# Ordering of the two heads' score matmuls that share a PSUM bank in the causal attention of a macaron block

A Trainium2 kernel in raw Bass, reviewed for correctness before it was run.

## The reference

~~~python
import numpy as np
import jax
import jax.numpy as jnp
def _softmax(x, axis=-1):
    return jax.nn.softmax(x, axis=axis)
def _gelu(x):
    return jax.nn.gelu(x, approximate=True)
def _silu(x):
    return jax.nn.silu(x)
def _sigmoid(x):
    return jax.nn.sigmoid(x)
def _layernorm(x, axis=-1, eps=1e-05):
    m = jnp.mean(x, axis=axis, keepdims=True)
    v = jnp.var(x, axis=axis, keepdims=True)
    return (x - m) / jnp.sqrt(v + eps)
def _scatter_add(tgt, idx, src, axis=0):
    return tgt.at[idx].add(src)
def _segment_sum(src, seg, n):
    return jax.ops.segment_sum(src, seg, n)
kernel_name = 'mk_macaron_d1_jaxref_r8_93d57e'
def setup_inputs(seed: int=0):
    np.random.seed(seed)
    _w = jnp.asarray
    def _L0_attn_setup():
        import jax, jax.numpy as jnp
        import numpy as np
        B, L, IN_DIM = (4, 256, 128)
        H, D = (16, 64)
        OUT_DIM = 128
        key = jax.random.key(seed)
        k1, k2, k3 = jax.random.split(key, 3)
        inputs = jax.random.normal(k1, (B, L, IN_DIM), dtype=jnp.float32)
        W_qkv = jax.random.normal(k2, (IN_DIM, 3 * H * D), dtype=jnp.float32) * IN_DIM ** (-0.5)
        W_out = jax.random.normal(k3, (H * D, OUT_DIM), dtype=jnp.float32) * (H * D) ** (-0.5)
        return {'inputs': inputs, 'W_qkv': W_qkv, 'W_out': W_out}
    _L0_attn_in = _L0_attn_setup()
    def _L0_ffn_setup():
        import jax, jax.numpy as jnp
        import numpy as np
        E, K = (8, 4)
        B, S, D = (4, 128, 128)
        H = D * 2 * 4 // 3
        def _swiglu(u, w1, w2, w3):
            h = jnp.einsum('...d,hd->...h', u, w1)
            v = jnp.einsum('...d,hd->...h', u, w2)
            return jnp.einsum('...h,dh->...d', jax.nn.sigmoid(h) * h * v, w3)
        key = jax.random.key(seed)
        ks = jax.random.split(key, 9)
        std = 0.02
        return {'x': jax.random.normal(ks[0], (B, S, D), jnp.float32), 'Wg': jax.random.normal(ks[1], (E, D), jnp.float32) * std, 'routing_bias': jnp.zeros((E,), jnp.float32), 'W1': jax.random.normal(ks[2], (E, H, D), jnp.float32) * std, 'W2': jax.random.normal(ks[3], (E, H, D), jnp.float32) * std, 'W3': jax.random.normal(ks[4], (E, D, H), jnp.float32) * std, 'Ws1': jax.random.normal(ks[5], (H, D), jnp.float32) * std, 'Ws2': jax.random.normal(ks[6], (H, D), jnp.float32) * std, 'Ws3': jax.random.normal(ks[7], (D, H), jnp.float32) * std}
    _L0_ffn_in = _L0_ffn_setup()
    _d = {'L0_attn_inputs': _L0_attn_in['inputs'], 'L0_attn_W_qkv': _L0_attn_in['W_qkv'], 'L0_attn_W_out': _L0_attn_in['W_out'], 'L0_ffn_Wg': _L0_ffn_in['Wg'], 'L0_ffn_routing_bias': _L0_ffn_in['routing_bias'], 'L0_ffn_W1': _L0_ffn_in['W1'], 'L0_ffn_W2': _L0_ffn_in['W2'], 'L0_ffn_W3': _L0_ffn_in['W3'], 'L0_ffn_Ws1': _L0_ffn_in['Ws1'], 'L0_ffn_Ws2': _L0_ffn_in['Ws2'], 'L0_ffn_Ws3': _L0_ffn_in['Ws3']}
    _x0 = _d['L0_attn_inputs']
    _d['L0_attn_inputs'] = jax.random.normal(jax.random.fold_in(jax.random.key(seed), 1), (4, 512, 128), dtype=_x0.dtype)
    del _x0
    return _d
def reference(L0_attn_inputs, L0_attn_W_qkv, L0_attn_W_out, L0_ffn_Wg, L0_ffn_routing_bias, L0_ffn_W1, L0_ffn_W2, L0_ffn_W3, L0_ffn_Ws1, L0_ffn_Ws2, L0_ffn_Ws3):
    def _L0_attn_ref(inputs, W_qkv, W_out):
        import jax, jax.numpy as jnp
        import numpy as np
        B, L, IN_DIM = (4, 256, 128)
        H, D = (16, 64)
        OUT_DIM = 128
        b, l, _ = inputs.shape
        qkv = inputs @ W_qkv
        q, k, v = jnp.split(qkv, 3, axis=-1)
        q = q.reshape(b, l, H, D)
        k = k.reshape(b, l, H, D)
        v = v.reshape(b, l, H, D)
        score = jnp.einsum('bihd,bjhd->bijh', q, k) / D ** 0.5
        mask = jnp.tril(jnp.ones((l, l), dtype=score.dtype))[None, :, :, None]
        masked_score = score * mask + 1e+30 * (mask - 1.0)
        wmat = jax.nn.softmax(masked_score, axis=2)
        out = jnp.einsum('bijh,bjhd->bihd', wmat, v).reshape(b, l, H * D)
        return out @ W_out
    def _L0_ffn_ref(x, Wg, routing_bias, W1, W2, W3, Ws1, Ws2, Ws3):
        import jax, jax.numpy as jnp
        import numpy as np
        E, K = (8, 4)
        B, S, D = (4, 128, 128)
        H = D * 2 * 4 // 3
        def _swiglu(u, w1, w2, w3):
            h = jnp.einsum('...d,hd->...h', u, w1)
            v = jnp.einsum('...d,hd->...h', u, w2)
            return jnp.einsum('...h,dh->...d', jax.nn.sigmoid(h) * h * v, w3)
        gate = jnp.einsum('bsd,ed->bse', x, Wg) + routing_bias
        _, top_idx = jax.lax.top_k(gate, K)
        mask = jax.nn.one_hot(top_idx, E, dtype=gate.dtype).sum(-2)
        masked_gate = jnp.where(mask > 0, gate, -jnp.inf)
        probs = jax.nn.softmax(masked_gate, axis=-1)
        weights = probs * mask
        out = _swiglu(x, Ws1, Ws2, Ws3)
        h1 = jnp.einsum('bsd,ehd->ebsh', x, W1)
        h2 = jnp.einsum('bsd,ehd->ebsh', x, W2)
        eo = jnp.einsum('ebsh,edh->ebsd', jax.nn.sigmoid(h1) * h1 * h2, W3)
        out = out + jnp.einsum('ebsd,bse->bsd', eo, weights)
        return out
    x = L0_attn_inputs
    x = x + 0.5 * _L0_ffn_ref(_layernorm(x, axis=-1), L0_ffn_Wg, L0_ffn_routing_bias, L0_ffn_W1, L0_ffn_W2, L0_ffn_W3, L0_ffn_Ws1, L0_ffn_Ws2, L0_ffn_Ws3)
    x = x + _L0_attn_ref(_layernorm(x, axis=-1), L0_attn_W_qkv, L0_attn_W_out)
    x = x + 0.5 * _L0_ffn_ref(_layernorm(x, axis=-1), L0_ffn_Wg, L0_ffn_routing_bias, L0_ffn_W1, L0_ffn_W2, L0_ffn_W3, L0_ffn_Ws1, L0_ffn_Ws2, L0_ffn_Ws3)
    return x
_drawn_inputs = setup_inputs
def setup_inputs(seed=0):
    import zlib
    import numpy as np
    out = dict(_drawn_inputs(seed))
    spreads = {'L0_ffn_routing_bias': (0.0, 0.8)}
    factors = {'L0_ffn_Wg': 8.0,
     'L0_ffn_W1': 8.0,
     'L0_ffn_W2': 8.0,
     'L0_ffn_W3': 8.0,
     'L0_ffn_Ws1': 6.105,
     'L0_ffn_Ws2': 6.013,
     'L0_ffn_Ws3': 6.045}
    for name, (base, spread) in spreads.items():
        noise = np.random.default_rng([zlib.crc32(name.encode()), seed]).standard_normal(out[name].shape)
        drawn = base * np.exp(spread * noise) if base else spread * noise
        out[name] = jnp.asarray(drawn.astype(out[name].dtype))
    for name, factor in factors.items():
        out[name] = (out[name] * factor).astype(out[name].dtype)
    return out
~~~

## The kernel before

This version failed with a data race:

~~~text
PsumBankConflict: PSUM bank conflict (core 0): PE WRITE(bank0) and the earlier PE WRITE(bank0) both use PSUM bank 0, partitions 0-31, and nothing orders them: the earlier instruction is PE instruction #713 and engine PE is only synchronized with PE instructions through #674. PSUM collision: two Tensor Engine matmuls from different row tiles (stationary operands at SBUF partitions 0 and 64, tiling mode 64x128) write the same PSUM bank quadrant (partitions 0-127 and 0-127) without ordering. The PE array runs different row tiles of one tiling mode concurrently; on trn2 this is NRT error 1004 (PSUM_COLLISION) at 4 or more fp32 columns per matmul and silently wrong sums at 1-2 columns. Order the two with a semaphore wait, or put them on different banks. (neuron-cc's scheduler fences such pairs, in a pass concourse does not run; Tile serializes the accesses to each PSUM bank.)
Prior Instruction I-2257 :  PE Matmult out=[dt.float32@bank0_set:[[512, 128], [1, 256]]] in=[dt.float32r@kh0_set:[[512, 64], [1, 256]], dt.float32r@ql0_set+128:[[512, 64], [1, 128]]] start_tensor_calc=False stop_tensor_calc=False tile_size=(64, 128) tile_position=(0, 0) 
Current Instruction I-2259 :  PE Matmult out=[dt.float32@bank0_set+256:[[512, 128], [1, 256]]] in=[dt.float32r@kh0_set+32768:[[512, 64], [1, 256]], dt.float32r@qh0_set+32896:[[512, 64], [1, 128]]] start_tensor_calc=True stop_tensor_calc=False tile_size=(64, 128) tile_position=(64, 0) 
~~~

~~~python
from contextlib import ExitStack
import concourse.bass as bass
from concourse import mybir
F32 = mybir.dt.float32
F32R = mybir.dt.float32r
F16 = mybir.dt.float16
BF16 = mybir.dt.bfloat16
U32 = mybir.dt.uint32
ALU = mybir.AluOpType
ACT = mybir.ActivationFunctionType
AX = mybir.AxisListType
P = 128
LN_EPS = 1e-5
TOP_K = 4
MASKED = -8e30
P_SCALE = 4096.0
class Signal:
    def __init__(self, sem):
        self.sem, self.value = sem, 0
class Queue:
    def __init__(self):
        self.steps, self.passed = [], {}
    def wait(self, *tokens):
        for signal, value in tokens:
            if self.passed.get(signal, 0) < value:
                self.passed[signal] = value
                self.steps.append(lambda eng, s=signal.sem, v=value: eng.wait_ge(s, v))
    def do(self, issue, signal=None, by=1):
        if signal is None:
            self.steps.append(issue)
            return None
        self.steps.append(lambda eng: issue(eng).then_inc(signal.sem, by))
        signal.value += by
        return signal, signal.value
    def play(self, eng):
        for step in self.steps:
            step(eng)
class Buffer:
    def __init__(self, tensor):
        self.t, self.free, self.ready = tensor, [], []
class Ring:
    def __init__(self, buffers):
        self.buffers, self.taken = buffers, 0
    def take(self):
        self.taken += 1
        return self.buffers[(self.taken - 1) % len(self.buffers)]
def macaron(nc, x, w_qkv, w_out, w_gate, routing_bias, w1, w2, w3, ws1, ws2, ws3, out, weight_scratch):
    B, L, D = x.shape
    E, HID, _ = w1.shape
    NE = E + 1
    NT = L // P
    INNER = w_out.shape[0]
    HEAD = 64
    PAIRS = INNER // P
    TILES = [(j * P, min(P, HID - j * P)) for j in range((HID + P - 1) // P)]
    NJ = len(TILES)
    assert D == P and L == 512 and NJ == 3 and 2 * HEAD == P
    with ExitStack() as ctx:
        def sb(name, shape, dt=F32):
            return ctx.enter_context(nc.sbuf_tensor(name, shape, dt))
        def bank(name):
            return Buffer(ctx.enter_context(nc.psum_tensor(name, [P, 512], F32)))
        def signal(name):
            return Signal(ctx.enter_context(nc.semaphore(name)))
        w1h, w1l = sb("w1h", [P, NE, HID], F32R), sb("w1l", [P, NE, HID], F32R)
        w2h, w2l = sb("w2h", [P, NE, HID], F32R), sb("w2l", [P, NE, HID], F32R)
        w3h, w3l = sb("w3h", [P, NE, NJ, D], F32R), sb("w3l", [P, NE, NJ, D], F32R)
        wqkvh, wqkvl = sb("wqkvh", [P, 3 * INNER], F32R), sb("wqkvl", [P, 3 * INNER], F32R)
        woh, wol = sb("woh", [P, PAIRS, D], F32R), sb("wol", [P, PAIRS, D], F32R)
        wgh, wgl = sb("wgh", [P, E], F32R), sb("wgl", [P, E], F32R)
        ident = sb("ident", [P, P])
        ident_b = sb("ident_b", [P, P], BF16)
        causal = sb("causal", [P, P], BF16)
        earlier = sb("earlier", [P, E, E])
        neg_half = sb("neg_half", [P, NT])
        bias_b = sb("bias_b", [P, E])
        v_max = sb("v_max", [P, 1])
        v_top = sb("v_top", [P, 1])
        v_pow = sb("v_pow", [P, 1])
        v_inv = sb("v_inv", [P, 1])
        v_scale = sb("v_scale", [P, 1])
        pv_scale = sb("pv_scale", [P, 1])
        xs = sb("xs", [P, B * NT, D])
        xs_ready = [[] for _ in range(B)]
        xn = Buffer(sb("xn", [P, NT, D]))
        stats = sb("stats", [P, NT, 6])
        moments = sb("moments", [P, NT, 2])
        var_eps = sb("var_eps", [P, NT])
        rstd = sb("rstd", [P, NT])
        xnT = Ring([(Buffer(sb(f"xnTh{i}", [P, L], F32R)), Buffer(sb(f"xnTl{i}", [P, L], F32R))) for i in range(2)])
        gate = sb("gate", [P, NT, E])
        top = sb("top", [P, NT])
        beats, ties = [xn.t[:, :, :].rearrange("p t d -> p (t d)")[:, k * NT * E * E:(k + 1) * NT * E * E]
                       .rearrange("p (t i j) -> p t i j", t=NT, i=E) for k in range(2)]
        rank = sb("rank", [P, NT, E])
        shifted = sb("shifted", [P, NT, E])
        expo = sb("expo", [P, NT, E])
        chosen = sb("chosen", [P, NT, E])
        total = sb("total", [P, NT])
        inv_total = sb("inv_total", [P, NT])
        route = Buffer(sb("route", [P, NT, E]))
        routeT = Buffer(sb("routeT", [NT * E, P]))
        wide = Ring([Buffer(sb(f"wide{i}", [P, NT, P])) for i in range(2)])
        silu = Ring([Buffer(sb(f"silu{i}", [P, L])) for i in range(2)])
        glu = Ring([Buffer(sb(f"glu{i}", [P, L])) for i in range(2)])
        gluh = Ring([Buffer(sb(f"gluh{i}", [P, L], F32R)) for i in range(3)])
        glul = Ring([Buffer(sb(f"glul{i}", [P, L], F32R)) for i in range(3)])
        acc = Buffer(sb("acc", [P, L]))
        part = Buffer(sb("part", [P, L]))
        qk = [[Buffer(sb(f"{n}{i}", [P, L], F32R)) for n in ("qh", "ql", "kh", "kl")] for i in range(2)]
        vh, vl = Buffer(sb("vh", [P, NT, INNER], F16)), Buffer(sb("vl", [P, NT, INNER], F16))
        probs = Ring([Buffer(sb(f"probs{i}", [P, 512])) for i in range(3)])
        pTh = Ring([Buffer(sb(f"pTh{i}", [P, 512], F16)) for i in range(3)])
        pTl = Ring([Buffer(sb(f"pTl{i}", [P, 512], F16)) for i in range(3)])
        neg_max = sb("neg_max", [P, 2, NT, 2])
        row_sum = sb("row_sum", [P, 2, NT, 2])
        scaled_sum = sb("scaled_sum", [P, 2, NT, 2])
        inv_sum = sb("inv_sum", [P, 2, NT, 2])
        attn = Buffer(sb("attn", [P, NT, P]))
        aTh, aTl = Buffer(sb("aTh", [P, L], F32R)), Buffer(sb("aTl", [P, L], F32R))
        raw12 = [vh.t[:, :, :].rearrange("p t n -> p (t n)")[:, i * 1536:(i + 1) * 1536].bitcast(F32)
                 .rearrange("p (w j d) -> p w j d", w=2, j=3) for i in range(2)]
        raw3 = [vl.t[:, :, :].rearrange("p t n -> p (t n)")[:, i * 1024:i * 1024 + 2 * HID].bitcast(F32)
                for i in range(2)]
        raw_w = [probs.buffers[i].t[:, :] for i in range(2)]
        banks = Ring([bank(f"bank{i}") for i in range(4)])
        down_bank, y_bank = bank("down_bank"), bank("y_bank")
        o_banks = [bank("o_bank0"), bank("o_bank1")]
        x_in = [signal(f"x_in{b}") for b in range(B)]
        small_in = signal("small_in")
        raw_in = [signal(f"raw_in{i}") for i in range(2)]
        raw_w_in = [signal(f"raw_w_in{i}") for i in range(2)]
        route_stored = signal("route_stored")
        wide_in = [signal(f"wide_in{i}") for i in range(2)]
        stored = signal("stored")
        consts_made = signal("consts_made")
        pool_split = signal("pool_split")
        pool_small = signal("pool_small")
        turned = signal("turned")
        hidden_done = signal("hidden_done")
        down_done = signal("down_done")
        gate_done = signal("gate_done")
        qk_done = signal("qk_done")
        v_done = signal("v_done")
        scores_done = signal("scores_done")
        pv_done = signal("pv_done")
        y_done = signal("y_done")
        act_high = signal("act_high")
        act_silu = signal("act_silu")
        act_exp = signal("act_exp")
        act_copy = signal("act_copy")
        dve_low = signal("dve_low")
        dve_glu = signal("dve_glu")
        dve_acc = signal("dve_acc")
        dve_small = signal("dve_small")
        dve_max = signal("dve_max")
        SP, POOL, PE, ACTQ, DVE = Queue(), Queue(), Queue(), Queue(), Queue()
        def f32(ap):
            return ap.bitcast(F32)
        chunk_of = lambda t, b: t[b].rearrange("(t p) d -> p t d", p=P)
        x_tok = [SP.do(lambda e, b=b: e.dma_start(xs[:, b * NT:(b + 1) * NT, :], chunk_of(x, b)), x_in[b], 16)
                 for b in range(1)]
        wg_raw = attn.t[0:E, 0, :]
        SP.do(lambda e: e.dma_start(wg_raw, w_gate), small_in, 16)
        small_tok = SP.do(lambda e: e.dma_start(bias_b[:, :], routing_bias.rearrange("(a n) -> a n", a=1)
                                                .broadcast_to([P, E])), small_in, 16)
        raw_free = [[], []]
        raw_ready = {}
        def load_expert(n):
            i = n % 2
            SP.wait(*raw_free[i])
            srcs = [ws1, ws2] if n == 0 else [w1[n - 1], w2[n - 1]]
            for k, src in enumerate(srcs):
                SP.do(lambda e, k=k, src=src: e.dma_start(
                    raw12[i][:, k, 0:2, :], src[0:2 * P, :].rearrange("(j p) d -> p j d", p=P)), raw_in[i], 16)
                SP.do(lambda e, k=k, src=src: e.dma_start(raw12[i][0:HID - 2 * P, k, 2, :], src[2 * P:HID, :]),
                      raw_in[i], 16)
            raw_ready[n] = SP.do(lambda e: e.dma_start(raw3[i], ws3 if n == 0 else w3[n - 1]), raw_in[i], 16)
        raw_w_free = [[], []]
        wide_weights = [(w_qkv[:, c * 512:(c + 1) * 512], wqkvh[:, c * 512:(c + 1) * 512],
                         wqkvl[:, c * 512:(c + 1) * 512]) for c in range(3 * INNER // 512)]
        wide_weights += [(w_out.rearrange("(k p) d -> p k d", p=P)[:, 4 * c:4 * c + 4, :],
                          woh[:, 4 * c:4 * c + 4, :], wol[:, 4 * c:4 * c + 4, :]) for c in range(PAIRS // 4)]
        attn_weights = []
        def load_attention_weight(c):
            src, high, low = wide_weights[c]
            i = c % 2
            raw = raw_w[i] if c < 3 * INNER // 512 else raw_w[i].rearrange("p (k d) -> p k d", k=4)
            SP.wait(*raw_w_free[i])
            tok = SP.do(lambda e: e.dma_start(raw, src), raw_w_in[i], 16)
            POOL.wait(tok)
            tok = POOL.do(lambda e: e.tensor_copy(high, raw), pool_split)
            POOL.wait(tok)
            tok = POOL.do(lambda e: e.tensor_tensor(low, raw, f32(high), ALU.subtract), pool_split)
            raw_w_free[i] = [tok]
            attn_weights.append(tok)
        POOL.do(lambda e: e.memset(ident[:, :], 0.0), consts_made)
        POOL.do(lambda e: e.memset(causal[:, :], 0.0), consts_made)
        POOL.do(lambda e: e.memset(earlier[:, :, :], 1.0), consts_made)
        tok = POOL.do(lambda e: e.memset(neg_half[:, :], -0.5), consts_made)
        POOL.wait(tok)
        tok = POOL.do(lambda e: e.affine_select(out=ident[:, :], in_=ident[:, :], compare_op=ALU.not_equal, fill=1.0,
                                                base=0, pattern=[[-1, P]], channel_multiplier=1), consts_made)
        POOL.do(lambda e: e.affine_select(out=causal[:, :], in_=causal[:, :], compare_op=ALU.is_ge, fill=MASKED,
                                          base=0, pattern=[[-1, P]], channel_multiplier=1), consts_made)
        POOL.do(lambda e: e.affine_select(out=earlier[:, :, :], in_=earlier[:, :, :], compare_op=ALU.is_gt, fill=0.0,
                                          base=0, pattern=[[1, E], [-1, E]], channel_multiplier=0), consts_made)
        POOL.wait(tok)
        consts = POOL.do(lambda e: e.tensor_copy(ident_b[:, :], ident[:, :]), consts_made)
        bk = banks.take()
        PE.wait(consts, small_tok)
        tok = PE.do(lambda e: e.transpose(bk.t[:, 0:E], wg_raw, ident[0:E, 0:E]), turned)
        attn.free = [tok]
        ACTQ.wait(tok)
        tok = ACTQ.do(lambda e: e.activation(wgh[:, :], bk.t[:, 0:E], ACT.Copy), act_high)
        DVE.wait(tok)
        gate_weights = DVE.do(lambda e: e.tensor_tensor(wgl[:, :], bk.t[:, 0:E], f32(wgh[:, :]), ALU.subtract), dve_low)
        bk.free = [gate_weights]
        def split_bank(src, high, low, after, scale=None):
            ACTQ.wait(*after)
            t_high = ACTQ.do(lambda e: e.activation(high, src, ACT.Copy, scale=1.0 if scale is None else scale),
                             act_high)
            DVE.wait(t_high)
            hv = f32(high) if high.dtype == F32R else high
            if scale is None:
                t_low = DVE.do(lambda e: e.tensor_tensor(low, src, hv, ALU.subtract), dve_low)
            else:
                t_low = DVE.do(lambda e: e.scalar_tensor_tensor(low, src, scale, hv, ALU.mult, ALU.subtract), dve_low)
            return [t_high, t_low]
        expert_ready = {}
        def prepare_expert(n):
            i = n % 2
            PE.wait(raw_ready[n])
            ready = []
            for k, (high, low) in enumerate(((w1h, w1l), (w2h, w2l))):
                bk = banks.take()
                PE.wait(*bk.free)
                for j, (h0, m) in enumerate(TILES):
                    last = j == NJ - 1
                    tok = PE.do(lambda e, j=j, h0=h0, m=m, k=k, bk=bk: e.transpose(
                        bk.t[:, h0:h0 + m], raw12[i][0:m, k, j, :], ident[0:m, 0:m]), turned if last else None)
                bk.free = split_bank(bk.t[:, 0:HID], high[:, n, :], low[:, n, :], [tok])
                ready += bk.free
            bk = banks.take()
            PE.wait(*bk.free)
            for j, (h0, m) in enumerate(TILES):
                tok = PE.do(lambda e, j=j, h0=h0, m=m, bk=bk: e.transpose(
                    bk.t[0:m, j * D:(j + 1) * D], raw3[i][:, h0:h0 + m], ident[:, :]),
                    turned if j == NJ - 1 else None)
            raw_free[i] = [tok]
            m = TILES[-1][1]
            both = split_bank(bk.t[:, 0:2 * D], w3h[:, n, 0:2, :].rearrange("p j d -> p (j d)"),
                              w3l[:, n, 0:2, :].rearrange("p j d -> p (j d)"), [tok])
            DVE.wait(both[0])
            tail = split_bank(bk.t[0:m, 2 * D:3 * D], w3h[0:m, n, 2, :], w3l[0:m, n, 2, :], [tok, both[1]])
            bk.free = tail
            expert_ready[n] = ready + both + tail
        def three_pass(ps, high, low, mhigh, mlow, signal=None, first=True, last=True):
            PE.do(lambda e: e.matmul(ps, high, mhigh, start=first, stop=False))
            PE.do(lambda e: e.matmul(ps, high, mlow, start=False, stop=False))
            return PE.do(lambda e: e.matmul(ps, low, mhigh, start=False, stop=last), signal)
        def layer_norm(b):
            rows = [xs[:, b * NT + t, :] for t in range(NT)]
            DVE.wait(*xs_ready[b])
            for t in range(NT):
                tok = DVE.do(lambda e, t=t: e.bn_stats(stats[:, t, :], rows[t]), dve_small)
            DVE.wait(tok)
            for t in range(NT):
                tok = DVE.do(lambda e, t=t: e.bn_aggr(moments[:, t, :], stats[:, t, :]), dve_small)
            DVE.wait(tok)
            tok = DVE.do(lambda e: e.tensor_scalar(var_eps[:, :], moments[:, :, 1], LN_EPS, None, ALU.add), dve_small)
            POOL.wait(tok, consts)
            tok = POOL.do(lambda e: e.tensor_tensor(rstd[:, :], var_eps[:, :], neg_half[:, :], ALU.pow), pool_small)
            DVE.wait(tok, *xn.free)
            for t in range(NT):
                tok = DVE.do(lambda e, t=t: e.tensor_scalar(xn.t[:, t, :], rows[t], moments[:, t, 0:1],
                                                            rstd[:, t:t + 1], ALU.subtract, ALU.mult), dve_small)
            bk = banks.take()
            PE.wait(tok, *bk.free)
            for t in range(NT):
                tok = PE.do(lambda e, t=t: e.transpose(bk.t[:, t * P:(t + 1) * P], xn.t[:, t, :], ident[:, :]),
                            turned if t == NT - 1 else None)
            xn.free = [tok]
            xh, xl = xnT.take()
            ACTQ.wait(*xh.free)
            DVE.wait(*xl.free)
            bk.free = split_bank(bk.t[:, :], xh.t[:, :], xl.t[:, :], [tok])
            xh.ready = xl.ready = bk.free
            return xh, xl
        scratch_ready = {}
        def router(c, b, xh, xl):
            bk = banks.take()
            PE.wait(*bk.free, *xh.ready, gate_weights)
            for t in range(NT):
                s = slice(t * P, (t + 1) * P)
                tok = three_pass(bk.t[:, t * E:(t + 1) * E], xh.t[:, s], xl.t[:, s], wgh[:, :], wgl[:, :],
                                 gate_done if t == NT - 1 else None)
            rows_i = lambda a: a[:, :, :].unsqueeze(3).broadcast_to([P, NT, E, E])
            rows_j = lambda a: a[:, :, :].unsqueeze(2).broadcast_to([P, NT, E, E])
            over = lambda a: a[:, :].unsqueeze(2).broadcast_to([P, NT, E])
            def small(issue, *waits):
                DVE.wait(*waits)
                return DVE.do(issue, dve_small)
            tok = small(lambda e: e.tensor_tensor(gate[:, :, :], bk.t[:, 0:NT * E].rearrange("p (t n) -> p t n", t=NT),
                                                  bias_b[:, :].unsqueeze(1).broadcast_to([P, NT, E]), ALU.add),
                        tok, small_tok)
            bk.free = [tok]
            t_top = small(lambda e: e.tensor_reduce(top[:, :], gate[:, :, :], AX.X, ALU.max), tok)
            small(lambda e: e.tensor_tensor(beats, rows_j(gate), rows_i(gate), ALU.is_gt))
            tok = small(lambda e: e.tensor_tensor(ties, rows_j(gate), rows_i(gate), ALU.is_equal))
            t_shift = small(lambda e: e.tensor_tensor(shifted[:, :, :], gate[:, :, :], over(top), ALU.subtract), t_top)
            tok = small(lambda e: e.tensor_tensor(ties, ties,
                                                  earlier[:, :, :].unsqueeze(1).broadcast_to([P, NT, E, E]), ALU.mult),
                        tok, consts)
            ACTQ.wait(t_shift)
            t_exp = ACTQ.do(lambda e: e.activation(expo[:, :, :], shifted[:, :, :], ACT.Exp), act_exp)
            tok = small(lambda e: e.tensor_tensor(beats, beats, ties, ALU.add), tok)
            tok = small(lambda e: e.tensor_reduce(rank[:, :, :], beats, AX.X, ALU.add), tok)
            tok = small(lambda e: e.scalar_tensor_tensor(chosen[:, :, :], rank[:, :, :], float(TOP_K), expo[:, :, :],
                                                         ALU.is_lt, ALU.mult), tok, t_exp)
            tok = small(lambda e: e.tensor_reduce(total[:, :], chosen[:, :, :], AX.X, ALU.add), tok)
            tok = small(lambda e: e.reciprocal(inv_total[:, :], total[:, :]), tok)
            tok = small(lambda e: e.scalar_tensor_tensor(route.t[:, :, :], chosen[:, :, :], 0.5, over(inv_total),
                                                         ALU.mult, ALU.mult), tok, *route.free)
            bk = banks.take()
            PE.wait(tok, *bk.free)
            tok = PE.do(lambda e: e.transpose(bk.t[0:NT * E, 0:P], route.t[:, :, :].rearrange("p t n -> p (t n)"),
                                              ident[:, :]), turned)
            route.free = [tok]
            DVE.wait(tok, *routeT.free)
            tok = DVE.do(lambda e: e.tensor_copy(routeT.t[:, :], bk.t[0:NT * E, 0:P]), dve_small)
            bk.free = [tok]
            SP.wait(tok)
            tok = SP.do(lambda e: e.dma_start(weight_scratch[c], routeT.t[:, :]), route_stored, 16)
            routeT.free = [tok]
            scratch_ready[c] = tok
        def widen(c, e_n):
            n = wide.taken % 2
            buf = wide.take()
            SP.wait(scratch_ready[c], *buf.free)
            src = weight_scratch[c].rearrange("(t n) p -> n t p", t=NT)[e_n:e_n + 1].broadcast_to([P, NT, P])
            buf.ready = [SP.do(lambda e: e.dma_start(buf.t[:, :, :], src), wide_in[n], 16)]
            return buf
        def feed_forward(c, b, xh, xl, prepare):
            work = [(n, j) for n in range(NE) for j in range(NJ)]
            tiles = {}
            if prepare:
                load_expert(0)
                load_expert(1)
                prepare_expert(0)
                router(c, b, xh, xl)
            def hidden(i):
                n, j = work[i]
                h0, m = TILES[j]
                b1, b2 = banks.take(), banks.take()
                PE.wait(*b1.free, *xh.ready, *expert_ready[n])
                t1 = three_pass(b1.t[0:m, :], w1h[:, n, h0:h0 + m], w1l[:, n, h0:h0 + m], xh.t[:, :], xl.t[:, :],
                                hidden_done)
                PE.wait(*b2.free)
                t2 = three_pass(b2.t[0:m, :], w2h[:, n, h0:h0 + m], w2l[:, n, h0:h0 + m], xh.t[:, :], xl.t[:, :],
                                hidden_done)
                s, g, gh, gl = silu.take(), glu.take(), gluh.take(), glul.take()
                ACTQ.wait(t1, *s.free)
                ts = ACTQ.do(lambda e: e.activation(s.t[0:m, :], b1.t[0:m, :], ACT.Silu), act_silu)
                b1.free = [ts]
                DVE.wait(t2, ts, *g.free)
                tg = DVE.do(lambda e: e.tensor_tensor(g.t[0:m, :], s.t[0:m, :], b2.t[0:m, :], ALU.mult), dve_glu)
                b2.free = s.free = [tg]
                ACTQ.wait(tg, *gh.free)
                th = ACTQ.do(lambda e: e.activation(gh.t[0:m, :], g.t[0:m, :], ACT.Copy), act_high)
                POOL.wait(th, tg, *gl.free)
                tl = POOL.do(lambda e: e.tensor_tensor(gl.t[0:m, :], g.t[0:m, :], f32(gh.t[0:m, :]), ALU.subtract),
                             pool_split)
                g.free = [th, tl]
                tiles[i] = (gh, gl, [th, tl])
            def down(i):
                n, j = work[i]
                m = TILES[j][1]
                gh, gl, ready = tiles.pop(i)
                PE.wait(*ready)
                if j == 0:
                    PE.wait(*down_bank.free)
                tok = three_pass(down_bank.t[:, :], w3h[0:m, n, j, :], w3l[0:m, n, j, :], gh.t[0:m, :], gl.t[0:m, :],
                                 down_done, first=j == 0, last=j == NJ - 1)
                gh.free = gl.free = [tok]
                if j < NJ - 1:
                    return
                if n == 0:
                    DVE.wait(tok, *acc.free)
                    tok = DVE.do(lambda e: e.tensor_scalar(acc.t[:, :], down_bank.t[:, :], 0.5, None, ALU.mult),
                                 dve_acc)
                    down_bank.free = acc.ready = [tok]
                    return
                w = wides.pop(n)
                DVE.wait(tok, *w.ready, *part.free)
                tok = DVE.do(lambda e: e.tensor_tensor(part.t[:, :], down_bank.t[:, :],
                                                       w.t[:, :, :].rearrange("p t n -> p (t n)"), ALU.mult), dve_acc)
                w.free = down_bank.free = [tok]
                DVE.wait(tok, *acc.ready)
                tok = DVE.do(lambda e: e.tensor_tensor(acc.t[:, :], acc.t[:, :], part.t[:, :], ALU.add), dve_acc)
                part.free = acc.ready = [tok]
            wides = {}
            LAG = 2
            for i in range(len(work) + LAG):
                if i < len(work):
                    n, j = work[i]
                    if j == 0 and n + 1 < NE and prepare:
                        prepare_expert(n + 1)
                        if n + 2 < NE:
                            load_expert(n + 2)
                    hidden(i)
                if i >= LAG:
                    down(i - LAG)
                if i < len(work) and j == NJ - 1 and n + 1 < NE:
                    wides[n + 1] = widen(c, n)
                yield
            xh.free = xl.free = [(hidden_done, hidden_done.value)]
            bk = banks.take()
            PE.wait(*acc.ready, *bk.free)
            for t in range(NT):
                tok = PE.do(lambda e, t=t: e.transpose(bk.t[:, t * P:(t + 1) * P], acc.t[:, t * P:(t + 1) * P],
                                                       ident[:, :]), turned if t == NT - 1 else None)
            acc.free = [tok]
            add_to_stream(b, bk, tok)
        def add_to_stream(b, bk, tok):
            rows = xs[:, b * NT:(b + 1) * NT, :].rearrange("p t d -> p (t d)")
            DVE.wait(tok)
            tok = DVE.do(lambda e: e.tensor_tensor(rows, rows, bk.t[:, :], ALU.add), dve_acc)
            bk.free = [tok]
            xs_ready[b] = [tok]
        def value_range():
            DVE.wait(*attn_weights)
            tok = DVE.do(lambda e: e.tensor_reduce(v_max[:, :], f32(wqkvh[:, 2 * INNER:3 * INNER]), AX.X, ALU.max,
                                                   apply_absolute_value=True), dve_small)
            POOL.wait(tok)
            tok = POOL.do(lambda e: e.partition_all_reduce(v_top[:, :], v_max[:, :], P, bass.bass_isa.ReduceOp.max),
                          pool_small)
            DVE.wait(tok)
            tok = DVE.do(lambda e: e.tensor_scalar(v_max[:, :], v_top[:, :], 2.0 ** -100, 2.0 ** 100, ALU.max,
                                                   ALU.min), dve_small)
            DVE.wait(tok)
            tok = DVE.do(lambda e: e.tensor_scalar(v_pow[:, :].bitcast(U32), v_max[:, :].bitcast(U32), 0x7F800000,
                                                   None, ALU.bitwise_and), dve_small)
            DVE.wait(tok)
            tok = DVE.do(lambda e: e.reciprocal(v_inv[:, :], v_pow[:, :]), dve_small)
            DVE.wait(tok)
            DVE.do(lambda e: e.tensor_scalar(v_scale[:, :], v_inv[:, :], 8.0, None, ALU.mult), dve_small)
            return DVE.do(lambda e: e.tensor_scalar(pv_scale[:, :], v_inv[:, :], 8.0, P_SCALE, ALU.mult, ALU.mult),
                          dve_small)
        UNITS = [[(0, 3)], [(0, 2), (0, 0)], [(1, 3)], [(1, 2), (1, 0)], [(0, 1), (1, 1)]]
        SEGS = []
        for unit in UNITS:
            at, segs = 0, []
            for head, qt in unit:
                segs.append((head, qt, at))
                at += (qt + 1) * P
            SEGS.append(segs)
        NU = len(UNITS)
        def attention(b, xh, xl, scale_tok):
            qk_ready, probs_of, turned_of, o_last = {}, {}, {}, {}
            def project_v(t, half):
                cols = slice(half * 512, (half + 1) * 512)
                wide_cols = slice(2 * INNER + half * 512, 2 * INNER + (half + 1) * 512)
                s = slice(t * P, (t + 1) * P)
                bk = banks.take()
                PE.wait(*bk.free, *xh.ready, *attn_weights)
                tok = three_pass(bk.t[:, :], xh.t[:, s], xl.t[:, s], wqkvh[:, wide_cols], wqkvl[:, wide_cols], v_done)
                ACTQ.wait(scale_tok, *vh.free)
                DVE.wait(scale_tok, *vl.free)
                bk.free = split_bank(bk.t[:, :], vh.t[:, t, cols], vl.t[:, t, cols], [tok], v_scale[:, 0:1])
                return bk.free
            def project_qk(p):
                bufs = qk[p % 2]
                ready = []
                for k in range(2):
                    cols = slice(k * INNER + p * P, k * INNER + (p + 1) * P)
                    high, low = bufs[2 * k], bufs[2 * k + 1]
                    bk = banks.take()
                    PE.wait(*bk.free, *xh.ready, *attn_weights)
                    tok = three_pass(bk.t[:, :], wqkvh[:, cols], wqkvl[:, cols], xh.t[:, :], xl.t[:, :], qk_done)
                    ACTQ.wait(*high.free)
                    DVE.wait(*low.free)
                    bk.free = split_bank(bk.t[:, :], high.t[:, :], low.t[:, :], [tok],
                                         HEAD ** -0.5 if k == 0 else None)
                    ready += bk.free
                qk_ready[p] = ready
            def scores(n):
                p, u = divmod(n, NU)
                qh, ql, kh, kl = qk[p % 2]
                bk = banks.take()
                PE.wait(*bk.free, *qk_ready[p], consts)
                tok = None
                for head, qt, at in SEGS[u]:
                    rows = slice(head * HEAD, (head + 1) * HEAD)
                    q, keys = slice(qt * P, (qt + 1) * P), slice(0, (qt + 1) * P)
                    three_pass(bk.t[:, at:at + (qt + 1) * P], qh.t[rows, q], ql.t[rows, q],
                               kh.t[rows, keys], kl.t[rows, keys], last=False)
                    tok = PE.do(lambda e, a=at + qt * P: e.matmul(bk.t[:, a:a + P], ident_b[:, :], causal[:, :],
                                                                  start=False, stop=True), scores_done)
                for buf in qk[p % 2]:
                    buf.free = [tok]
                pr = probs.take()
                ACTQ.wait(*pr.free)
                DVE.wait(tok)
                par = p % 2
                maxima = []
                if u == 0:
                    ACTQ.wait(*sums_free[par])
                for head, qt, at in SEGS[u]:
                    maxima.append(DVE.do(lambda e, h=head, q=qt, at=at: e.tensor_reduce(
                        neg_max[:, par, q, h:h + 1], bk.t[:, at:at + (q + 1) * P], AX.X, ALU.max, negate=True),
                        dve_max))
                ACTQ.wait(maxima[-1])
                for head, qt, at in SEGS[u]:
                    tok = ACTQ.do(lambda e, h=head, q=qt, at=at: e.activation(
                        pr.t[:, at:at + (q + 1) * P], bk.t[:, at:at + (q + 1) * P], ACT.Exp,
                        bias=neg_max[:, par, q, h:h + 1], accum_out=row_sum[:, par, q, h:h + 1]), act_exp)
                bk.free = [tok]
                probs_of[n] = (pr, tok)
            def turn(n):
                u = n % NU
                pr, tok = probs_of.pop(n)
                cols = sum((qt + 1) * P for _, qt, _ in SEGS[u])
                bk = banks.take()
                PE.wait(tok, *bk.free)
                for k in range(cols // P):
                    tok = PE.do(lambda e, k=k: e.transpose(bk.t[:, k * P:(k + 1) * P], pr.t[:, k * P:(k + 1) * P],
                                                           ident[:, :]), turned if k == cols // P - 1 else None)
                pr.free = [tok]
                th, tl = pTh.take(), pTl.take()
                ACTQ.wait(*th.free)
                DVE.wait(*tl.free)
                bk.free = split_bank(bk.t[:, 0:cols], th.t[:, 0:cols], tl.t[:, 0:cols], [tok], P_SCALE)
                turned_of[n] = (th, tl, bk.free)
            def weigh(n):
                p, u = divmod(n, NU)
                th, tl, ready = turned_of.pop(n)
                o = o_banks[p % 2]
                PE.wait(*ready, *v_ready)
                if u == 0:
                    PE.wait(*o.free)
                for head, qt, at in SEGS[u]:
                    dst = o.t[:, (qt * 2 + head) * HEAD:(qt * 2 + head + 1) * HEAD]
                    dims = slice(p * P + head * HEAD, p * P + (head + 1) * HEAD)
                    for kt in range(qt + 1):
                        blk = slice(at + kt * P, at + (kt + 1) * P)
                        tok = three_pass(dst, th.t[:, blk], tl.t[:, blk], vh.t[:, kt, dims], vl.t[:, kt, dims],
                                         pv_done if kt == qt else None, first=kt == 0, last=kt == qt)
                th.free = tl.free = [tok]
                o_last[p] = tok
            def finish_pair(p):
                par = p % 2
                o = o_banks[par]
                DVE.wait((act_exp, exp_of_pair[p]))
                tok = DVE.do(lambda e: e.tensor_scalar(scaled_sum[:, par], row_sum[:, par], pv_scale[:, 0:1], None,
                                                       ALU.mult), dve_small)
                sums_free[par] = [tok]
                DVE.wait(tok)
                tok = DVE.do(lambda e: e.reciprocal(inv_sum[:, par], scaled_sum[:, par]), dve_small)
                DVE.wait(tok, o_last[p], *attn.free)
                tok = DVE.do(lambda e: e.tensor_tensor(
                    attn.t[:, :, :].rearrange("p q (h d) -> p (q h) d", h=2),
                    o.t[:, :].rearrange("p (s d) -> p s d", d=HEAD),
                    inv_sum[:, par].rearrange("p q h -> p (q h)").unsqueeze(2).broadcast_to([P, NT * 2, HEAD]),
                    ALU.mult), dve_acc)
                o.free = [tok]
                bk = banks.take()
                PE.wait(tok, *bk.free)
                for t in range(NT):
                    tok = PE.do(lambda e, t=t: e.transpose(bk.t[:, t * P:(t + 1) * P], attn.t[:, t, :], ident[:, :]),
                                turned if t == NT - 1 else None)
                attn.free = [tok]
                ACTQ.wait(*aTh.free)
                DVE.wait(*aTl.free)
                bk.free = split_bank(bk.t[:, :], aTh.t[:, :], aTl.t[:, :], [tok])
                aTh.ready = bk.free
            def project_out(p):
                PE.wait(*aTh.ready)
                if p == 0:
                    PE.wait(*y_bank.free)
                tok = three_pass(y_bank.t[:, :], woh[:, p, :], wol[:, p, :], aTh.t[:, :], aTl.t[:, :], y_done,
                                 first=p == 0, last=p == PAIRS - 1)
                aTh.free = aTl.free = [tok]
                return tok
            v_ready = []
            exp_of_pair = {}
            project_qk(0)
            for t in range(NT):
                for half in range(INNER // 512):
                    v_ready += project_v(t, half)
            tail = {}
            for n in range(NU * PAIRS + 5):
                if n % NU == 2 and n // NU + 1 < PAIRS:
                    project_qk(n // NU + 1)
                if n < NU * PAIRS:
                    scores(n)
                    exp_of_pair[n // NU] = act_exp.value
                if 1 <= n <= NU * PAIRS:
                    turn(n - 1)
                if 2 <= n <= NU * PAIRS + 1:
                    weigh(n - 2)
                m = n - 2
                if m >= 0 and m % NU == NU - 1 and m // NU < PAIRS:
                    finish_pair(m // NU)
                m = n - 4
                if m >= 0 and m % NU == NU - 1 and m // NU < PAIRS:
                    tok = project_out(m // NU)
                yield
            vh.free = vl.free = [(pv_done, pv_done.value)]
            xh.free = xl.free = [(qk_done, qk_done.value), (v_done, v_done.value)]
            yT = attn.t[:, :, :].rearrange("p t d -> p (t d)")
            ACTQ.wait(tok, *attn.free)
            tok = ACTQ.do(lambda e: e.activation(yT[:, :], y_bank.t[:, :], ACT.Copy), act_copy)
            y_bank.free = [tok]
            bk = banks.take()
            PE.wait(tok, *bk.free)
            for t in range(NT):
                tok = PE.do(lambda e, t=t: e.transpose(bk.t[:, t * P:(t + 1) * P], yT[:, t * P:(t + 1) * P],
                                                       ident[:, :]), turned if t == NT - 1 else None)
            attn.free = [tok]
            add_to_stream(b, bk, tok)
        sums_free = [[], []]
        ORDER = [("ff1", 0), ("ff1", 1), ("att", 0), ("ff1", 2), ("att", 1), ("ff2", 0), ("ff1", 3), ("att", 2),
                 ("ff2", 1), ("att", 3), ("ff2", 2), ("ff2", 3)]
        for b in range(B):
            if b > 0:
                x_tok.append(SP.do(lambda e, b=b: e.dma_start(xs[:, b * NT:(b + 1) * NT, :], chunk_of(x, b)),
                                   x_in[b], 16))
            xs_ready[b] = [x_tok[b]]
        scale_tok = None
        normed = layer_norm(0)
        for pos, (kind, b) in enumerate(ORDER):
            xh, xl = normed
            if kind == "att":
                if scale_tok is None:
                    scale_tok = value_range()
                    vh.free, vl.free = raw_free[0] + raw_free[1], raw_free[0] + raw_free[1]
                    for i in range(2):
                        probs.buffers[i].free = raw_w_free[i]
                layer = attention(b, xh, xl, scale_tok)
            else:
                layer = feed_forward(pos, b, xh, xl, prepare=pos == 0)
            steps = 0
            for _ in layer:
                steps += 1
                if pos == 0 and steps % 3 == 0 and steps // 3 <= len(wide_weights):
                    load_attention_weight(steps // 3 - 1)
                if steps == 16 and pos + 1 < len(ORDER):
                    nxt, nb = ORDER[pos + 1]
                    normed = layer_norm(nb)
                    if nxt != "att":
                        router(pos + 1, nb, *normed)
            if kind == "ff2":
                SP.wait(*xs_ready[b])
                last = SP.do(lambda e, b=b: e.dma_start(chunk_of(out, b), xs[:, b * NT:(b + 1) * NT, :]), stored, 16)
        SP.wait(last, (route_stored, route_stored.value))
        block = ctx.enter_context(nc.Block())
        block.sync(SP.play)
        block.gpsimd(POOL.play)
        block.tensor(PE.play)
        block.scalar(ACTQ.play)
        block.vector(DVE.play)
_INS = ["L0_attn_inputs", "L0_attn_W_qkv", "L0_attn_W_out", "L0_ffn_Wg", "L0_ffn_routing_bias", "L0_ffn_W1",
        "L0_ffn_W2", "L0_ffn_W3", "L0_ffn_Ws1", "L0_ffn_Ws2", "L0_ffn_Ws3"]
def kernel(**inputs):
    import numpy as np
    import concourse.bacc as bacc
    from concourse.bass_utils import run_bass_kernel_spmd
    nc = bacc.Bacc("TRN2", target_bir_lowering=False, num_devices=1)
    arrays, args = {}, []
    for name in _INS:
        a = np.ascontiguousarray(inputs[name])
        arrays[f"in_{name}"] = a
        args.append(nc.dram_tensor(f"in_{name}", a.shape, mybir.dt.from_np(a.dtype), kind="ExternalInput").ap())
    shape = inputs["L0_attn_inputs"].shape
    out = nc.dram_tensor("out", shape, F32, kind="ExternalOutput").ap()
    experts = inputs["L0_ffn_Wg"].shape[0]
    tiles = shape[1] // P
    scratch = nc.dram_tensor("weight_scratch", (3 * shape[0], tiles * experts, P), F32, kind="Internal").ap()
    macaron(nc, *args, out, scratch)
    result = run_bass_kernel_spmd(nc, [arrays], core_ids=[0])
    return result.results[0]["out"]
~~~

## The change

The attention packs score blocks of several query tiles into one 512-column PSUM bank. One unit holds query tile 1 of both heads of a pair, whose operands sit at SBUF partitions 0-63 and 64-127 and so use different row tiles of the PE array. The edit makes the Tensor Engine wait for the first head's score group to complete before it starts the second head's group in the same bank. Units that hold a single head keep their back-to-back issue.

~~~diff
--- before.py
+++ after.py
@@ -488,10 +488,12 @@
                 p, u = divmod(n, NU)
                 qh, ql, kh, kl = qk[p % 2]
                 bk = banks.take()
                 PE.wait(*bk.free, *qk_ready[p], consts)
-                tok = None
+                first_head, tok = SEGS[u][0][0], None
                 for head, qt, at in SEGS[u]:
+                    if head != first_head:
+                        PE.wait(tok)
                     rows = slice(head * HEAD, (head + 1) * HEAD)
                     q, keys = slice(qt * P, (qt + 1) * P), slice(0, (qt + 1) * P)
                     three_pass(bk.t[:, at:at + (qt + 1) * P], qh.t[rows, q], ql.t[rows, q],
                                kh.t[rows, keys], kl.t[rows, keys], last=False)
~~~

## The check

The check is the build for the chip, then a run in the instruction-level simulator with its race detector on. The run must end, and the outputs must be finite and agree with the reference within bounds. The ways it can end:

A. it passes
B. a data race: two accesses to the same memory (SBUF, PSUM or DRAM) that nothing orders, a PSUM bank conflict among them
C. a semaphore race: a wait that different increments can meet, or an increment or clear that is not ordered with a wait and can change what the wait sees
D. deadlock or hang: instructions wait on each other for ever, whether the build finds the cycle, the simulator stops, or the run times out
E. NaN or inf turns up in an output or on the way
F. wrong values: finite, but they differ from the reference by more than the check allows
G. a read of memory that was never written or still holds another tile's data, or an access out of bounds
H. the build refuses the kernel: no space, an operand or instruction that the hardware rules do not allow, or a check of the builder such as low-precision accumulation
I. the chip stops the program with an error

## The review, before the run

**The reported collision.** Only the unit `[(0, 1), (1, 1)]` mixes heads in one bank; its SEGS are (0,1,0) and (1,1,256). When head 1 arrives, `tok` is the `scores_done` value carried by head 0's causal matmul, the last PE instruction of that group. By count, head 0's third pass is PE #713 and the causal matmul is #714. `PE.wait(tok)` therefore synchronises PE through #714, which covers all three 64-row passes. The wait precedes head 1's first pass, so none of its three passes can overlap head 0's.

**The wait itself.** `tok` is a (signal, value) pair that has already been emitted, so it is not None when the branch is taken. Only PE increments `scores_done`, in order, so no other increment can satisfy the wait. PE waits on an instruction already issued ahead of it, so it cannot block itself. `Queue.wait` drops a wait only if PE has already passed that value, and here the value is new each time.

**Other row-tile pairs.** The 64-row passes of units with one head stay in one row tile. Across units, a bank is reused only after `PE.wait(*bk.free, ...)`. That token is the ACT exp, which waited on `maxima[-1]`, which followed `DVE.wait(tok)` on the last `scores_done`. All other matmuls and transposes start at partition 0, including the K=85 tail.

**Open groups in one bank.** Segment 1 is finished, causal matmul included, before segment 2's `start=True` clears the written bits. `weigh` finishes its kt loop per destination before the next start, so no partial sum is lost.

**Code past the old stopping point.**
- `finish_pair(0)` runs at n=6, right after `weigh(4)`. It waits on `o_last[p]`, on `exp_of_pair[p]` and on `attn.free`.
- `o.free` is waited on when u==0, two pairs later. Each pair alternates between two o banks.
- `row_sum[:, par]` is rewritten by ACT only after `sums_free[par]`. `neg_max` is rewritten by DVE after `finish_pair` of the same parity, which waited on the exps. The units cover all eight (qt, head) slots, so the sum read has no unwritten columns.
- `project_out` runs at n=5p+8 and waits on `aTh.ready`. The next split waits on `aTh.free`, which is `y_done`. The last one runs at n=43 of 45 trips.
- `y_bank` has one start (p=0) and one stop (p=7). ACT reads it after the last `y_done`, and the next attention waits on `y_bank.free`.
- `vh.free` and `vl.free` take the final `pv_done`. `xh.free` takes `qk_done` and `v_done`. The two xnT buffers alternate, and the prior layer's frees are set before step 16 takes the other buffer.
- ORDER never normalises a batch before its previous layer has emitted `xs_ready`.

**Deadlock.** Every wait names a token emitted earlier in Python order, and each queue plays in that order. A cycle is impossible.

**DMA semaphores.** `route_stored` has one store in flight, since DVE waits on `routeT.free`. `wide_in`, `raw_in` and `raw_w_in` are per slot and refilled only after their readers. `stored` is waited on only at its total.

**Numerics.** The o bank holds 4096·p·v·8/v_pow, and `pv_scale` divides out exactly that. v scaled this way is a few hundred at most, so it fits fp16. The mask of -8e30 gives exp of 0, and the diagonal keeps each row's maximum finite. The three-pass split leaves a small error. A router flip needs a near-tie between ranks 4 and 5, which is unlikely at that precision.

**Least trusted place.** It is the tail of attention, `finish_pair` through `project_out`, because the failing run stopped before it. Its waits and layouts close on reading: (q h) order matches `qt * 2 + head`, and `woh[:, p, :]` matches the pair's (h d) rows.

Chances: A 0.86, B 0.05, C 0.01, D 0.01, E 0.01, F 0.04, G 0.01, H 0.01, I 0.00.

Forecast: A

## The result

The version gave wrong values.

~~~text
output 0 (4, 512, 128): relative error 9.938e-01 (under 2e-2 is asked for); farthest at (3, 150, 74): -15.287162780761719 for 6.852966785430908
~~~

## The repair

A later version passed the same check. Against the failing version:

~~~diff
--- before.py
+++ after.py
@@ -322,14 +322,14 @@
             tok = small(lambda e: e.reciprocal(inv_total[:, :], total[:, :]), tok)
             tok = small(lambda e: e.scalar_tensor_tensor(route.t[:, :, :], chosen[:, :, :], 0.5, over(inv_total),
                                                          ALU.mult, ALU.mult), tok, *route.free)
-            bk = banks.take()
-            PE.wait(tok, *bk.free)
-            tok = PE.do(lambda e: e.transpose(bk.t[0:NT * E, 0:P], route.t[:, :, :].rearrange("p t n -> p (t n)"),
+            bt = banks.take()
+            PE.wait(tok, *bt.free)
+            tok = PE.do(lambda e: e.transpose(bt.t[0:NT * E, 0:P], route.t[:, :, :].rearrange("p t n -> p (t n)"),
                                               ident[:, :]), turned)
             route.free = [tok]
             DVE.wait(tok, *routeT.free)
-            tok = DVE.do(lambda e: e.tensor_copy(routeT.t[:, :], bk.t[0:NT * E, 0:P]), dve_small)
-            bk.free = [tok]
+            tok = DVE.do(lambda e: e.tensor_copy(routeT.t[:, :], bt.t[0:NT * E, 0:P]), dve_small)
+            bt.free = [tok]
             SP.wait(tok)
             tok = SP.do(lambda e: e.dma_start(weight_scratch[c], routeT.t[:, :]), route_stored, 16)
             routeT.free = [tok]
~~~

## Which parts matter

Each of these was run through the same check:

- only the part of the repair at lines 325 to 327 (from `bk = banks.take()`) of the failing version: gave wrong values ("output 0 (4, 512, 128): relative error 8.582e+00 (under 2e-2 is asked for); farthest at (0, 0, 57): -491.34954833984375 for -18.335208892822266")

## Why

**The fault.** In `router`, one Python name stands for two PSUM banks, and a deferred lambda reads that name too late. `Queue.do` does not issue anything. It stores the lambda in `steps`, and `play` calls it after the whole program has been traced. A Python closure looks up a local variable when it is called, not when it is written.

`router` takes the gate bank with `bk = banks.take()`. It then queues the gate evacuation, whose lambda contains `bk.t[:, 0:NT * E].rearrange("p (t n) -> p t n", t=NT)`. Further down the same function runs `bk = banks.take()` again for the transpose of `route`. When `play` calls the first lambda, `bk` is the second bank.

The gate matmuls do not suffer. `three_pass(bk.t[:, t * E:(t + 1) * E], ...)` evaluates its argument at trace time, so they write the first bank. The DVE add reads the next bank of the ring.

**The first router, counted.** The `w_gate` transpose takes bank0 and `layer_norm(0)` takes bank1. `prepare_expert(0)` takes bank2, bank3 and bank0. `router` then takes bank1 for the gates and bank2 for the transpose. Bank2 columns 0 to 31 still hold transposed `ws1`, so `gate[p, t, n]` becomes `ws1[t*8+n, p]` plus the bias.

Those numbers are finite and small, and the softmax turns them into ordinary weights for the wrong experts. No take lies between the two takes in `router`, so all eight feed-forward layers route on leftovers of the next bank.

**Why only the values object.** The waits were built eagerly and are correct for the first bank. Bank2 had been written, and DVE had already read it in `split_bank` after PE finished. The later transpose into bank2 waits for `route`, which depends on that read. Nothing is unwritten or unordered in this first case, and the run reported no race in the later ones. The relative error of 9.938e-01 is the first sign.

**The change under review.** The lines in `scores` are not the cause. The earlier version had the same router, but its run stopped at the bank conflict before any output was compared. The new run reports no conflict, and the repair keeps those lines.

**The repair.** Renaming the second bank to `bt` leaves `bk` bound to the gate bank, so the queued gate add reads what the matmuls wrote. This cures the cause.

The run of the first part alone (`bt = banks.take()`, its wait and the transpose) shows that the rename must reach the reader. With only that part, `tensor_copy(routeT.t[:, :], bk.t[0:NT * E, 0:P])` copies from the gate bank while the transpose lands in `bt`. In the first router, columns 0 to 31 there are raw gate logits and columns 32 to 127 are the normalised-x transposes left by `layer_norm(0)`. Used as expert weights these are not bounded by 0.5, which agrees with the larger error of 8.582e+00.

`bt.free = [tok]` makes the next taker of that bank wait for the copy; its separate effect was not run. Binding the bank in the gate lambda with `bk=bk`, as `prepare_expert` does, should also suffice (not run).

The evidence shows no dump of `gate`, so the exact path to the element at (3, 150, 74) is not shown.

## On a chip

The harm would be the same on a chip: the wrong bank is fixed in the instruction's operand when the program is built, so the experts would be chosen and weighted from stale PSUM data, with no error. This rests on the code; no run on a chip is shown.

## The review in hindsight

The review looked for faults in "Code past the old stopping point" and put its least trust in the attention tail "because the failing run stopped before it." That gave the code ahead of the stop more trust than the run had earned. A run that ends in a bank conflict compares no outputs, so that run had not checked the router's values.

On the router's values the review said only that "A router flip needs a near-tie between ranks 4 and 5". That treats the gates as correct and asks about rounding. It never asked which bank the gate add reads.

The review did use the deferred playback, in "each queue plays in that order", but only for waits and deadlock. Applying it to operands would have shown the fault: for each lambda, ask whether a captured name is assigned again later in the same function. `router` has two `bk = banks.take()` lines with an unbound lambda using `bk` between them. The `bk=bk` defaults in `prepare_expert` mark the hazard.

The reading of `PE.wait(tok)` in `scores` agrees with the run, which no longer reports the conflict.

## What to carry to other kernels

Where instructions are queued as lambdas and issued later, check every captured name for a later assignment in the same function; helper arguments are evaluated at once, captured names are not, so a matmul and its reader can end up on different banks. Waits built eagerly stay correct for the intended buffer, so a race detector can stay silent. When a repair removes an early stop, reread the code before that stop for values too, since the earlier run compared none. When a buffer is renamed, carry the name through to its reader: the run of half the rename gave a larger error.
